# A change to a kernel

A Trainium2 kernel in raw Bass. Each change is traced through the code before it is run; then its result is given, and at the end why.

## The inputs

From the reference program:

~~~python
kernel_name = 'mk_vit_tower_cls_d2_tok_img1024_r4_108501'
~~~

The reference program's inputs, by name, type and shape:

~~~text
x: float32 [8, 1, 512, 256]
cls_tok: float32 [1, 1, 256]
L0_tok_w_qkv: float32 [768, 256]
L0_tok_b_qkv: float32 [768]
L0_tok_w_out: float32 [256, 256]
L0_tok_b_out: float32 [256]
L0_attn_W_alpha_w: float32 [256, 256]
L0_attn_W_alpha_b: float32 [256]
L0_attn_W_B_w: float32 [256, 256]
L0_attn_W_B_b: float32 [256]
L0_attn_W_C_w: float32 [256, 256]
L0_attn_W_C_b: float32 [256]
L0_attn_D_param: float32 [256]
L0_attn_ln_w: float32 [256]
L0_attn_ln_b: float32 [256]
L0_ffn_w1: float32 [1024, 256]
L0_ffn_conv_w: float32 [1024, 1, 3]
L0_ffn_conv_b: float32 [1024]
L0_ffn_w2: float32 [256, 1024]
L1_attn_W_in: float32 [1024, 256]
L1_attn_conv_w: float32 [512, 1, 4]
L1_attn_conv_b: float32 [512]
L1_attn_A_log: float32 [512, 16]
L1_attn_W_dt: float32 [512, 64]
L1_attn_b_dt: float32 [512]
L1_attn_W_B: float32 [16, 256]
L1_attn_W_C: float32 [16, 256]
L1_attn_W_out: float32 [256, 512]
L1_ffn_w_gate: float32 [1024, 256]
L1_ffn_w_up: float32 [1024, 256]
L1_ffn_w_down: float32 [256, 1024]
~~~

## The kernel

This version passes the check below. Parts that the changes do not touch are left out, as marked.

~~~python
from contextlib import ExitStack
import numpy as np
import concourse.bass as bass
from concourse import mybir
F32 = mybir.dt.float32
BF16 = mybir.dt.bfloat16
ALU = mybir.AluOpType
ACT = mybir.ActivationFunctionType
AX_X = mybir.AxisListType.X
RADD = bass.bass_isa.ReduceOp.add
B, S, D = 8, 512, 256
T = S + 1
P = 128
KT = D // P
H, HD = 16, 16
HG = 4
NG = H // HG
QT = S // P
HID = 1024
HT = HID // P
DI, NS, DTR = 512, 16, 64
DT = DI // P
PAIR = 2
# ... lines 24 to 29 left out
BANK = 512
ROWS_MAX = 6 * HD
KROWS = ROWS_MAX + 2
# ... lines 33 to 111 left out
FILLS = {}
for _i, _f in enumerate(plan_fills()):
    if _f:
        FILLS[_f] = (_i % 4, sum(1 for _s, _ in FILLS.values() if _s == _i % 4))
NFILL = [sum(1 for s, _ in FILLS.values() if s == k) for k in range(4)]
# ... lines 117 to 125 left out
def shift_places():
    todo = [(h, t) for h in range(HEADS) for t in range(QT)]
    at = {}
    for s in range(LAG_ST, STEPS):
        for t in range(QT):
# ... lines 131 to 135 left out
VALUES = {LAG_PV + HG * g + t: [(g, t)] for g in range(2, 5) for t in range(QT)}
VALUES.update({n + s: [(g, t) for t in ts] for g, s in ((0, 12), (1, 15)) for n, ts in enumerate(((0,), (1,), (2, 3)))})
VALUES.update({30: [(5, 0)], 31: [(5, 1)], 32: [(5, 2), (5, 3)], 34: [(6, t) for t in range(QT)],
               STEPS - 1: [(7, t) for t in range(QT)]})
# ... lines 140 to 145 stand in the diff
        for t in range(QT):
            if s < HEADS:
                u.append(("S", s, t))
            if t == M_TILE:
# ... lines 150 to 155 left out
def build(nc, x, w, scratch, out):
    with ExitStack() as ctx:
# ... lines 158 to 160 left out
        def signal(name):
            signals.append(ctx.enter_context(nc.semaphore(name)))
            return signals[-1]
# ... lines 164 to 175 left out
        sel = sb("sel", [96, 32], BF16)
        ones96 = sb("ones96", [96, P], BF16)
        bc0 = sb("bc0", [96, PAIR, 32], BF16)
        first = sb("first", [P, PAIR, 32])
        b0 = sb("b0", [P, PAIR, NS, DT])
# ... lines 181 to 184 left out
        ident = sb("ident", [P, P])
# ... lines 186 to 195 left out
        bcp = sb("bcp", [96, PAIR, T + 1], BF16)
        big = sb("big", [P, 2 * (2 * HT * T + 16)])
# ... lines 198 to 210 left out
        W8 = HT * T + 8
# ... lines 212 to 223 left out
        def big_un(p):
            o = p * 2 * W8
            return big[:, o:o + KT * T].rearrange("p (c t) -> p c t", c=KT)
        def big_sq(p):
            o = p * 2 * W8 + KT * T
            return big[:, o:o + KT * T].rearrange("p (c t) -> p c t", c=KT)
        def big4(p, n):
            o = p * 2 * W8 + 2 * KT * T + n * DT * T
            return big[:, o:o + DT * T].rearrange("p (c t) -> p c t", c=DT)
# ... lines 233 to 238 left out
        def mid4(p, n):
            o = p * 4 * DT * T + n * DT * T
            return mid[:, o:o + DT * T].rearrange("p (c t) -> p c t", c=DT)
# ... lines 242 to 244 left out
        def tap(c, k):
            o = 3 * PE_CONV.index(c) + k
            return onorm[:, :, :].rearrange("p g q -> p (g q)")[:, o * P:(o + 1) * P]
        W4 = DT * S
        def st(n, i):
            o = (0, 3)[n] * W4 + i % (3, 2)[n] * W4
            return big[:, o:o + W4].rearrange("p (c t) -> p c t", c=DT)
        def c_row(i):
            o = 5 * W4 + (i % 2) * S
            return big[:, o:o + S]
        def b_row(i):
# ... lines 256 to 262 stand in the diff
            o = s * 2 * BANK + BANK - SPLIT
            return psum[0:rows, o:o + T]
        def flat_slot(name, p):
            s, _ = FILLS[name, p]
            return psum[:, s * 2 * BANK:s * 2 * BANK + BANK]
        def chunk(name, p, c):
            s, _ = FILLS[name, p]
            bank = psum[:, s * 2 * BANK:s * 2 * BANK + len(CHUNKS) * P].rearrange("p (c m) -> p c m", m=P)
            return bank[:, c]
        def unit(key):
            b = UNITS[key] % 3
            return psum[:, b * BANK:(b + 1) * BANK]
        def normed(r):
            if r < NG:
                return onorm[:, r]
            return spare_v[r - 2] if r < NG + 2 else big[:, (r - NG - 2) * S:(r - NG - 1) * S]
        def st_unit(v):
            o = (4 + 2 * (v % 2)) * BANK
            return psum[:, o:o + 2 * BANK].rearrange("p (k q) -> p k q", k=2)
        pv_bank = psum[:, 3 * BANK:4 * BANK]
# ... lines 283 to 291 stand in the diff
        weights_in = ctx.enter_context(nc.semaphore("weights_in"))
        raw_in = ctx.enter_context(nc.semaphore("raw_in"))
        setup_pool = ctx.enter_context(nc.semaphore("setup_pool"))
        setup_dve = ctx.enter_context(nc.semaphore("setup_dve"))
        setup_act = ctx.enter_context(nc.semaphore("setup_act"))
# ... lines 297 to 299 left out
        full = [signal(f"slot{k}_full") for k in range(4)]
# ... lines 301 to 355 left out
        bc_split = signal("bc_split")
# ... lines 357 to 360 left out
        dt_ready = signal("dt_ready")
        dtx_ready = signal("dtx_ready")
        b_spread = signal("b_spread")
        c_spread = signal("c_spread")
# ... lines 365 to 370 stand in the diff
        b_copied = signal("b_copied")
        b_pool = signal("b_pool")
        tail_pool = signal("tail_pool")
        tail_dve = signal("tail_dve")
        y_tail = signal("y_tail")
        scanned = signal("scanned")
        hc_ready = signal("hc_ready")
        y_summed = signal("y_summed")
        gated = signal("gated")
# ... lines 380 to 413 left out
        readers = {}
        for p in range(PAIR):
            for k, name in enumerate(QK_ORDER):
                readers[name, p] = (qk_rest, 12 + k + 1 if p else 3 * k + 1)
            for q in (0, 2, 3, 4):
                readers[f"mean{q}", p] = (ln_centered, ln_of(q, p))
                readers[f"var{q}", p] = (ln_rstd, 2 * PAIR * max(q, 1) + (2 * p if q == 4 else p) + 1)
            for q in range(4):
                readers[f"T{q}", p] = (token_max, 2 * q_of(q, p))
                readers[f"I{q}", p] = (rows_copied, 2 * q_of(q, p) - 1)
                readers[f"S{q}", p] = (rows_copied, 2 * q_of(q, p))
            for c in range(2):
                readers[f"v{c}", p] = (v_ready, 2 * p + c + 1)
                readers[f"a{c}", p] = (alpha_ready, 2 * p + c + 1)
                readers[f"u{c}", p] = (u_ready, 2 * p + c + 1)
                readers[f"c{c}", p] = (h1_part, 2 * p + c + 1)
                readers[f"g{c}", p] = (res_scaled, 2 * p + c + 1)
                readers[f"y{c}", p] = (res_scaled, 2 * PAIR + 2 * p + c + 1)
                readers[f"w{c}", p] = (h3_ready, 3 * p + c + 2)
            for c in range(HT):
                if c in PE_CONV:
                    readers[f"v{c}c", p] = (f_silu, HT * p + c + 1)
                readers[f"f{c}", p] = (f_copied if c in POOL_F else f_dve, tile_count(POOL_F, p, c))
                readers[f"G{c}", p] = (g_copied if c in POOL_G else g_dve, tile_count(POOL_G, p, c))
                readers[f"U{c}", p] = (prod, HT * p + c + 1)
            for c in range(DT):
                readers[f"x{c}", p] = (m_tap, 3 * (DT * p + c) + 3)
# ... lines 441 to 447 stand in the diff
            eng.wait_ge(full[s], n + 1)
        block = ctx.enter_context(nc.Block())
        @block.sync
        def _(sp):
# ... lines 452 to 454 left out
            for n, (_, name) in enumerate(raw_w):
                v = w[name].rearrange("(k p) c -> p k c", p=P)
                sp.dma_start(big[:, n * raw_n:(n + 1) * raw_n].rearrange("p (k c) -> p k c", k=v.shape[1]),
# ... lines 458 to 466 left out
            def turn(i, last):
# ... lines 468 to 496 left out
                def stack_max(m):
                    h0, n = MAX_GROUPS[m]
                    sp.wait_ge(unit_free, UNITS["M", m] + 1)
                    for c in range(2):
                        sp.dma_start(q_stack[ROWS_MAX + c:ROWS_MAX + c + 1, h0 % H:h0 % H + n, :],
                                     nm_rows[0:QT * n, c, :]).then_inc(nm_stacked, 16)
# ... lines 503 to 533 left out
        def _(pe):
# ... lines 535 to 537 left out
            def turn_products(i):
# ... lines 539 to 543 left out
                def fill(name, p, products, rows=P):
                    slot_free(name, p)
                    o = slot(name, p, rows)
                    for a, b in ((0, SPLIT), (SPLIT, T)):
                        for n, (lhs, rhs) in enumerate(products):
                            mm = nc.tensor.matmul(o[:, a:b], lhs, rhs[:, a:b], start=(n == 0),
# ... lines 550 to 557 left out
                def convolve(p, c):
                    slot_free(f"v{c}c", p)
                    o, f = slot(f"v{c}c", p), padded(p, c)
                    for a, b in ((0, SPLIT), (SPLIT, T)):
                        for k in range(3):
                            mm = nc.tensor.matmul(o[:, a:b], tap(c, k), f[:, a + k:b + k], start=(k == 0), stop=(k == 2))
# ... lines 564 to 578 left out
                def token_maxima(q, pairs=range(PAIR)):
                    for p in pairs:
# ... lines 581 to 589 left out
                        for c, (t0, n) in enumerate(CHUNKS):
                            mm = nc.tensor.transpose(chunk(f"T{q}", p, c)[0:n, :], mid1(p, 6)[:, t0:t0 + n], ident[:, :])
                        mm.then_inc(full[FILLS[f"T{q}", p][0]], 1)
                def token_rows(q, pairs=range(PAIR)):
                    for p in pairs:
                        if f"I{q}_{p}" in WARM:
                            warm(f"I{q}", p, WARM[f"I{q}_{p}"])
                        for name, which, step in (("I", 2, q_inverse(q, p)), ("S", 3, q_step(q, p, Q_STEPS[q]))):
# ... lines 598 to 600 left out
                            for c, (t0, n) in enumerate(CHUNKS):
                                mm = nc.tensor.matmul(o[:, t0:t0 + n], tok[0:n, p, which, c:c + 1].broadcast_to([n, P]),
                                                      ident[0:n, 0:n], start=True, stop=True)
                            mm.then_inc(full[FILLS[f"{name}{q}", p][0]], 1)
                def down_project(f, name, wt):
                    for p in range(PAIR):
                        for c in range(KT):
                            slot_free(f"{name}{c}", p)
                        for tiles in (range(DVE_TILES), range(DVE_TILES, HT)):
# ... lines 610 to 613 left out
                            for c in range(KT):
                                o = slot(f"{name}{c}", p)
                                for a, b in ((0, SPLIT), (SPLIT, T)):
                                    for k in tiles:
                                        mm = nc.tensor.matmul(o[:, a:b], wt[:, k, c * P:(c + 1) * P],
# ... lines 619 to 622 left out
                def heads_product(name, p):
                    slot_free(name, p)
                    wt, c = (wq if name[0] == "q" else wk), int(name[1])
                    for k in range(KT):
                        mm = nc.tensor.matmul(flat_slot(name, p), wt[:, k, c * P:(c + 1) * P], xin[:, p, k],
                                              start=(k == 0), stop=(k == KT - 1))
                    mm.then_inc(full[FILLS[name, p][0]], 1)
                def v_product(p, c):
                    slot_free(f"v{c}", p)
                    o = flat_slot(f"v{c}", p).rearrange("p (t e) -> p t e", t=2)
                    for t in range(2):
                        q0 = (2 * c + t) * P
                        for k in range(KT):
                            mm = nc.tensor.matmul(o[:, t], xin[:, p, k, q0:q0 + P], wv[:, k],
# ... lines 637 to 646 left out
                    nc.tensor.matmul(unit(("S", h, t)), q_stack[0:ROWS_MAX, h % H, t * P:(t + 1) * P],
                                                  k_stack[0:ROWS_MAX, h % H, :], start=True, stop=True).then_inc(
                                                      unit_full, 1)
                def shifted(h, t):
# ... lines 651 to 658 left out
                    mm = nc.tensor.matmul(st_unit(v)[:, t % 2], k_stack[0:KROWS, h % H, t * P:(t + 1) * P],
# ... lines 660 to 662 left out
                def values(g, t):
# ... lines 664 to 667 left out
                    for j in range(HG):
                        mm = nc.tensor.matmul(pv_bank[32 * j:32 * j + 32, :], vaug[:, g // NG, t, HG * (g % NG) + j],
# ... lines 670 to 672 left out
                def project_group(p, c, g):
                    mm = nc.tensor.matmul(unit(("O", p, c)), wo[:, g, c * P:(c + 1) * P], normed(NG * p + g),
# ... lines 675 to 677 left out
                for s in range(STEPS):
                    for t in range(QT):
# ... lines 680 to 686 left out
                        if t == M_TILE:
                            for m, (h0, n) in enumerate(MAX_GROUPS):
                                if s == h0 + n:
                                    unit_ready(("M", m))
                                    pe.wait_ge(unit_free, UNITS["S", s - 1, QT - 1] + 1)
                                    nc.tensor.transpose(unit(("M", m))[0:QT * n, 0:P], negmax[:, m % 2, 0:QT * n],
                                                        ident[:, :]).then_inc(unit_full, 1)
# ... lines 694 to 762 left out
                        pe.wait_ge(ln_normed, q_of(3, p))
                    fill("bc", p, [(wbc[:, k], big_un(p)[:, k]) for k in range(KT)], rows=96)
                step_products(1)
                inputs("x", wx, 0)
# ... lines 767 to 774 stand in the diff
                pe.wait_ge(z_silu, DT * PAIR)
                pe.wait_ge(bc_split, 6 * PAIR)
                def spread_row(k, r, o):
                    return nc.tensor.matmul(o, sel[:, r:r + 1].broadcast_to([96, P]), bcp[:, k // NS, 1:T],
                                            start=True, stop=True)
                def spread_b(k):
                    if k:
                        pe.wait_ge(b_copied, k)
                    spread_row(k, k % NS, b_psum).then_inc(b_spread, 1)
                def spread_c(k):
                    if k:
# ... lines 786 to 801 stand in the diff
                        for k in range(DT):
                            mm = nc.tensor.matmul(c_psum[:, PAIR * c:PAIR * c + PAIR], wout[:, k, c * P:(c + 1) * P],
                                                  y0[:, k, :], start=(k == 0), stop=(k == DT - 1))
                    mm.then_inc(w_first_full, 1)
                def project(o, p, c):
                    for k in range(DT):
                        mm = nc.tensor.matmul(o, wout[:, k, c * P:(c + 1) * P], mid4(p, 0)[:, k, 1:T],
                                              start=(k == 0), stop=(k == DT - 1))
                    return mm
                spread_b(0)
                project_first()
                spread_b(1)
                spread_c(0)
# ... lines 815 to 822 stand in the diff
                            pe.wait_ge(w_copied, 1)
                        else:
                            pe.wait_ge(b_copied, NS * PAIR)
# ... lines 826 to 832 stand in the diff
                    else:
                        pe.wait_ge(tail_dve, c - TAIL_DVE + 1)
                    nc.tensor.matmul(y_psum[:, c], ident[:, :], st(1, PAIR * NS - 1)[:, c], start=False,
                                     stop=True).then_inc(y_tail, 1)
# ... lines 837 to 842 left out
                def project_last(c):
                    slot_free(f"w{c}", 1)
                    project(flat_slot(f"w{c}", 1), 1, c).then_inc(full[FILLS[f"w{c}", 1][0]], 1)
                pe.wait_ge(scanned, DT * NS * PAIR)
                mean4(0)
                pe.wait_ge(c_copied, NS * PAIR)
                pe.wait_ge(tail_dve, DT - TAIL_DVE)
                pe.wait_ge(gated, PAIR * DT)
# ... lines 851 to 873 left out
                for s in range(4):
                    pe.wait_ge(full[s], NFILL[s])
                pe.drain().then_inc(pe_done, 1)
            def first_products(turn):
# ... lines 878 to 880 left out
                for name in QK_ORDER:
                    wt, c = (wq if name[0] == "q" else wk), int(name[1])
                    for k in range(KT):
                        mm = nc.tensor.matmul(flat_slot(name, 0), wt[:, k, c * P:(c + 1) * P], xin[:, 0, k],
                                              start=(k == 0), stop=(k == KT - 1))
                    mm.then_inc(full[FILLS[name, 0][0]], 1)
# ... lines 887 to 892 left out
        def _(act):
            def run(o, a, func, **kw):
                return nc.scalar.activation(o, a, func, **kw)
# ... lines 896 to 899 left out
            run(aneg[:, :], vec[:, VEC["alog"]:VEC["alog"] + DT * NS], ACT.Exp).then_inc(setup_act, 1)
            act.wait_ge(setup_dve, SETUP_DVE)
            with act.Fori(0, TURNS) as i:
                act.wait_ge(turn_start, i + 1)
                act.nop(nofuse=True)
                def copy_rows(q, pairs=range(PAIR)):
                    for p in pairs:
                        for n, name in enumerate(("I", "S")):
                            wait_full(act, f"{name}{q}", p)
                            run(mid1(p, 8 + n), slot(f"{name}{q}", p), ACT.Copy).then_inc(rows_copied, 1)
                def round_last(q, p):
                    o, y = mid_bf(p, 5, HT)[:, DVE_TILES:], big8(p, 0)[:, DVE_TILES:]
                    act.wait_ge(pool_scaled, PAIR * (q // 2) + p + 1)
                    run(y, y, ACT.Identity, bias=round_bias[:, 0:1]).then_inc(q_lifted, 1)
                    act.wait_ge(q_lifted, PAIR * (q // 2) + p + 1)
                    run(o, y, ACT.Identity, bias=round_bias[:, 1:2]).then_inc(q_ready, 1)
# ... lines 916 to 943 left out
                def exponentials(h, u):
# ... lines 945 to 950 left out
                    run(probs[:, h // HG % 2, h % HG, 2 * u:2 * u + 2], st_unit(v), ACT.Exp,
                        scale=HD ** -0.5).then_inc(probs_ready, 1)
# ... lines 953 to 957 left out
                def invert_sums(r):
# ... lines 959 to 961 left out
                    run(normed(r), normed(r), ACT.Exp, scale=-1.0).then_inc(l_inverse, 1)
# ... lines 963 to 975 left out
                for p in range(PAIR):
                    act.wait_ge(ln_normed, q_of(0, p))
                    for c in range(KT):
                        run(mid2(p, 1)[:, c], mid2(p, 1)[:, c], ACT.Identity, bias=col("lnb", c),
                                      scale=col("lnw", c)).then_inc(affine, 1)
                act.wait_ge(pads, 4)
                for p in range(PAIR):
                    for c in range(KT):
                        wait_full(act, f"a{c}", p)
                        run(mid2(p, 3)[:, c, 1:T], slot(f"a{c}", p)[:, 1:T], ACT.Sigmoid, bias=col("ba", c)).then_inc(
                            alpha_ready, 1)
                    for c in range(KT):
                        wait_full(act, f"u{c}", p)
                        run(mid2(p, 4)[:, c], slot(f"u{c}", p), ACT.Identity, bias=col("bB", c)).then_inc(u_ready, 1)
# ... lines 990 to 993 left out
                for s in range(PAIR * HT + 5):
                    p, c = divmod(s, HT)
                    if s < PAIR * HT and c in POOL_F:
                        wait_full(act, f"f{c}", p)
                        run(big8(p, 0)[:, c], slot(f"f{c}", p), ACT.Copy).then_inc(f_copied, 1)
                    p, c = divmod(s - 2, HT)
                    if 0 <= p < PAIR and c not in PE_CONV:
                        act.wait_ge(f_pool if c in POOL_F else f_dve, tile_count(POOL_F, p, c))
                        run(big8(p, 1)[:, c], big8(p, 0)[:, c], ACT.Identity, bias=col("cb", c),
                                     scale=col("cw", 3 * c + 1)).then_inc(f_mid, 1)
                    p, c = divmod(s - 5, HT)
                    if 0 <= p < PAIR and c in PE_CONV:
                        wait_full(act, f"v{c}c", p)
                        run(big8(p, 1)[:, c], slot(f"v{c}c", p), ACT.Silu, bias=col("cb", c)).then_inc(f_silu, 1)
                    elif 0 <= p < PAIR:
                        act.wait_ge(f_tap2, tile_count(PE_CONV, p, c))
                        run(big8(p, 1)[:, c], big8(p, 1)[:, c], ACT.Silu).then_inc(f_silu, 1)
# ... lines 1011 to 1015 left out
                def step_inputs(p):
                    for c in range(DT):
                        wait_full(act, f"d{c}", p)
                        run(mid4(p, 2)[:, c], slot(f"d{c}", p), ACT.Identity, bias=col("bdt", c)).then_inc(sp_pre, 1)
                def absolute(p):
                    act.wait_ge(sp_pre, DT * (p + 1))
                    run(mid4(p, 3), mid4(p, 2), ACT.Abs).then_inc(sp_act, 1)
                def exponential(p):
                    act.wait_ge(sp_act, 3 * p + 1)
                    run(mid4(p, 3), mid4(p, 3), ACT.Exp, scale=-1.0).then_inc(sp_act, 1)
                def logarithm(p):
                    act.wait_ge(sp_act, 3 * p + 2)
                    run(big4(p, 0), mid4(p, 3), ACT.Ln, bias=1.0).then_inc(sp_act, 1)
                def first_tap(p, c):
                    wait_full(act, f"x{c}", p)
                    run(mid4(p, 0)[:, c], slot(f"x{c}", p), ACT.Identity, bias=col("mb", c),
                                  scale=col("mw", 4 * c + 3)).then_inc(m_tap0, 1)
                def silu(p, c):
                    act.wait_ge(m_tap, 3 * (DT * p + c) + 3)
                    run(mid4(p, 0)[:, c], mid4(p, 0)[:, c], ACT.Silu).then_inc(m_silu, 1)
                def silu_z(p, c):
                    wait_full(act, f"z{c}", p)
                    run(mid4(p, 1)[:, c], slot(f"z{c}", p), ACT.Silu).then_inc(z_silu, 1)
# ... lines 1039 to 1045 left out
                first_tap(0, 1)
                first_tap(0, 2)
                exponential(1)
                first_tap(0, 3)
# ... lines 1050 to 1055 stand in the diff
                    first_tap(1, c)
                    silu(0, c)
                for c in range(DT):
                    silu_z(0, c)
# ... lines 1060 to 1064 left out
                act.wait_ge(bc_split, 6 * PAIR)
                act.wait_ge(z_silu, DT * PAIR)
                def copy_b(k):
                    if k >= 2:
# ... lines 1069 to 1074 stand in the diff
                        for c in range(DT):
                            j = DT * k + c
# ... lines 1077 to 1085 stand in the diff
                                    copy_b(0)
                                    act.wait_ge(w_first_full, 1)
                                    run(wy0[:, :], c_psum[:, 0:PAIR * KT], ACT.Copy).then_inc(w_first, 1)
                                if k >= 2:
# ... lines 1090 to 1097 stand in the diff
                def rstd4(p):
                    wait_full(act, "var4", p)
                    run(mid1(p, 14), slot("var4", p), ACT.Ln, bias=eps[:, 0:1]).then_inc(ln_rstd, 1)
                    act.wait_ge(ln_rstd, 8 * PAIR + 2 * p + 1)
                    run(mid1(p, 14), mid1(p, 14), ACT.Exp, scale=-0.5).then_inc(ln_rstd, 1)
# ... lines 1103 to 1108 left out
                for s in range(PAIR * HT + 5):
# ... lines 1110 to 1114 left out
                    if s < PAIR * HT and c in POOL_G:
                        wait_full(act, f"G{c}", p)
                        run(big8(p, 0)[:, c], slot(f"G{c}", p), ACT.Copy).then_inc(g_copied, 1)
                    p, c = divmod(s - 2, HT)
                    if 0 <= p < PAIR:
                        act.wait_ge(g_pool if c in POOL_G else g_dve, tile_count(POOL_G, p, c))
                        run(big8(p, 0)[:, c], big8(p, 0)[:, c], ACT.Silu).then_inc(g_silu, 1)
                    p, c = divmod(s - 5, HT)
                    if 0 <= p < PAIR:
# ... lines 1124 to 1126 left out
                        run(mid1(p, 4 + c % 2) if c else mid1(p, 6), big8(p, 1)[:, c], ACT.Abs).then_inc(prod_abs, 1)
# ... lines 1128 to 1134 left out
        def _(dve):
# ... lines 1136 to 1180 left out
            with dve.Fori(0, TURNS) as i:
# ... lines 1182 to 1211 left out
                def scales(q, p):
                    wait_full(dve, f"T{q}", p)
                    m, step, inv, scale, up = (tok[:, p, k] for k in range(5))
# ... lines 1215 to 1290 left out
                    V.tensor_reduce(negmax[:, m % 2, k:k + 1], unit(("S", h, t)), AX_X, ALU.max,
                                    negate=True).then_inc(unit_free, 1)
# ... lines 1293 to 1456 left out
                dve.wait_ge(bc_split, 6 * PAIR)
                V.tensor_tensor(bc0[:, :, :], sel[:, :].unsqueeze(1).broadcast_to([96, PAIR, 32]),
                                bcp[:, :, 0:1].broadcast_to([96, PAIR, 32]), ALU.mult).then_inc(bc_first, 1)
# ... lines 1460 to 1467 left out
                dve.wait_ge(first_copied, 1)
                for p in range(PAIR):
                    V.tensor_tensor(bxc0[:, p], first[:, p, 0:NS], first[:, p, NS:2 * NS], ALU.mult).then_inc(
# ... lines 1471 to 1480 left out
                for p in range(PAIR):
                    V.tensor_tensor(b0[:, p], dx0[:, p].unsqueeze(1).broadcast_to([P, NS, DT]),
                                    first[:, p, 0:NS].unsqueeze(2).broadcast_to([P, NS, DT]), ALU.mult).then_inc(
                                        first_state, 1)
                def spread(k):
                    dve.wait_ge(b_spread, k + 1)
                    if k >= 3:
                        dve.wait_ge(hc_ready, k - 2)
                    m = b_dve(k)
                    dve.wait_ge(dtx_ready, k // NS + 1)
                    V.tensor_tensor(st(0, k)[:, 0:m], mid4(k // NS, 3)[:, 0:m, 1:T],
                                    b_psum.unsqueeze(1).broadcast_to([P, m, S]), ALU.mult).then_inc(b_used, 1)
                def gate(c):
                    dve.wait_ge(y_summed, NS)
                    V.tensor_tensor(mid4(0, 0)[:, c, 1:T], y_psum[:, c], mid4(0, 1)[:, c, 1:T],
                                    ALU.mult).then_inc(gated, 1)
# ... lines 1497 to 1502 left out
                def finish_scan():
                    k = PAIR * NS - 1
                    dve.wait_ge(c_copied, k + 1)
                    dve.wait_ge(y_summed, k - 1)
                    for c in range(TAIL_DVE, DT):
                        dve.wait_ge(scanned, DT * k + c + 1)
                        V.tensor_tensor(st(1, k)[:, c], st(0, k)[:, c], c_psum, ALU.mult).then_inc(tail_dve, 1)
# ... lines 1510 to 1515 left out
                    for n, c in enumerate(TAIL_ORDER):
                        dve.wait_ge(y_tail, n + 1)
                        V.tensor_tensor(mid4(PAIR - 1, 0)[:, c, 1:T], y_psum[:, c], mid4(PAIR - 1, 1)[:, c, 1:T],
                                        ALU.mult).then_inc(gated, 1)
                dve.wait_ge(z_silu, DT * PAIR)
                for p in range(PAIR):
                    V.scalar_tensor_tensor(out=y0[:, :, p], in0=dx0[:, p], scalar=s0[:, p:p + 1],
                                           in1=mid4(p, 1)[:, :, 0], op0=ALU.mult, op1=ALU.mult).then_inc(first_state, 1)
                dve.wait_ge(first_state, PAIR + 6)
                spread(0)
                for k in range(PAIR * NS):
                    p, n = divmod(k, NS)
                    if k and k + 1 < PAIR * NS:
                        spread(k + 1)
                    dve.wait_ge(b_used, k + 1)
                    for c in range(DT):
# ... lines 1532 to 1538 stand in the diff
                        if k == NS + 1:
                            gate(c)
                finish_scan()
                def centre4(p):
                    wait_full(dve, "mean4", p)
# ... lines 1544 to 1553 left out
                add_output(1, 0, flat_slot("w0", 1))
                normalise4(0)
                wait_full(dve, "w1", 1)
                add_output(1, 1, flat_slot("w1", 1))
# ... lines 1558 to 1561 left out
                for s in range(PAIR * HT + 6):
# ... lines 1563 to 1569 left out
                    if s < PAIR * HT and c not in POOL_G:
                        dve.wait_ge(rows_copied, 2 * q_of(2, p))
                        wait_full(dve, f"G{c}", p)
                        V.tensor_tensor(big8(p, 0)[:, c], slot(f"G{c}", p), mid1(p, 9), ALU.mult).then_inc(g_dve, 1)
# ... lines 1574 to 1591 left out
        def _(pool):
            G = nc.gpsimd
            G.memset(ident[:, :], 0.0).then_inc(setup_pool, 1)
            G.memset(sel[:, :], 0.0).then_inc(setup_pool, 1)
# ... lines 1596 to 1603 left out
            G.partition_all_reduce(wtot[:, :], wsum[:, :], P, RADD).then_inc(setup_pool, 1)
            pool.wait_ge(setup_dve, SETUP_DVE)
            with pool.Fori(0, TURNS) as i:
# ... lines 1607 to 1609 left out
                G.memset(k_stack[ROWS_MAX:KROWS, :, :], 1.0).then_inc(pads, 1)
                pool.wait_ge(pads, 1)
                G.memset(vaug[:, :, :, :, HD:32].rearrange("p b k h e -> p (b k h) e"), 1.0).then_inc(pads, 1)
                for k, c in enumerate(QK_PLACE):
                    pool.wait_ge(qk_mid, k + 1)
                    G.tensor_tensor(parts[1][:, 2, c], qkf[:, 1, c], parts[1][:, 1, c], ALU.subtract).then_inc(qk_low, 1)
                for g in range(DVE_NORM):
                    pool.wait_ge(l_inverse, 2 * g + 2)
                    r = normed(g)
                    G.tensor_tensor(lsum[:, :], lsum[:, :], r, ALU.mult).then_inc(o_steps, 1)
                    pool.wait_ge(o_steps, 3 * g + 1)
                    G.tensor_scalar(lsum[:, :], lsum[:, :], -1.0, 2.0, ALU.mult, ALU.add).then_inc(o_steps, 1)
                    G.tensor_tensor(r, osb[:, :], r, ALU.mult).then_inc(o_steps, 1)
                    pool.wait_ge(o_steps, 3 * g + 3)
                    G.tensor_tensor(r, r, lsum[:, :], ALU.mult).then_inc(o_normed, 1)
                for p in range(PAIR):
                    if p == 0:
                        pool.wait_ge(pv_done, NGRP)
                    G.memset(mid2(p, 3)[:, :, 0:1], 0.0).then_inc(pads, 1)
                pool.wait_ge(unit_full, UNITS["O", PAIR - 1, 1] + 1)
                for c in PE_CONV:
                    for k in range(3):
                        G.tensor_scalar(tap(c, k), ident[:, :], col("cw", 3 * c + k), 0.0, ALU.mult, ALU.add).then_inc(
                            taps_ready, 1)
                for p in range(PAIR):
                    for columns in pad_columns(p):
                        G.memset(columns, 0.0).then_inc(taps_ready, 1)
                for p in range(PAIR):
                    pool.wait_ge(rows_copied, 2 * q_of(0, p))
                    for c in POOL_F:
                        pool.wait_ge(f_copied, tile_count(POOL_F, p, c))
                        G.tensor_tensor(big8(p, 0)[:, c], big8(p, 0)[:, c], mid1(p, 9), ALU.mult).then_inc(f_pool, 1)
                for p in range(PAIR):
                    pool.wait_ge(rows_copied, 2 * q_of(1, p) - 1)
                    G.tensor_tensor(
                        big8(p, 0)[:, DVE_TILES:], big8(p, 1)[:, DVE_TILES:],
                        mid1(p, 8).unsqueeze(1).broadcast_to([P, HT - DVE_TILES, T]), ALU.mult).then_inc(pool_scaled, 1)
                for p in range(PAIR):
                    e, u1 = mid4(p, 3), big4(p, 1)
                    pool.wait_ge(sp_round, p + 1)
                    G.tensor_tensor(u1, e, u1, ALU.subtract).then_inc(sp_sum, 1)
                    pool.wait_ge(sp_act, 3 * p + 3)
                    pool.wait_ge(sp_sum, 2 * p + 1)
                    G.tensor_tensor(u1, big4(p, 0), u1, ALU.add).then_inc(sp_sum, 1)
                for p in range(PAIR):
                    pool.wait_ge(dt_ready, p + 1)
                    pool.wait_ge(m_silu, DT * (p + 1))
                    G.tensor_tensor(mid4(p, 3), mid4(p, 2), mid4(p, 0), ALU.mult).then_inc(dtx_ready, 1)
                def spread_pool(k):
                    m = b_dve(k)
# ... lines 1660 to 1667 stand in the diff
                for k in range(PAIR * NS - 1):
                    pool.wait_ge(scanned, DT * (k + 1))
                    pool.wait_ge(c_copied, k + 1)
                    if k >= 2:
                        pool.wait_ge(y_summed, k - 1)
                    G.tensor_tensor(st(1, k), st(0, k), c_row(k).unsqueeze(1).broadcast_to([P, DT, S]), ALU.mult).then_inc(
                        hc_ready, 1)
# ... lines 1675 to 1677 left out
                pool.wait_ge(c_copied, k + 1)
                pool.wait_ge(y_summed, k - 1)
                for c in range(TAIL_DVE):
                    pool.wait_ge(scanned, DT * k + c + 1)
                    G.tensor_tensor(st(1, k)[:, c], st(0, k)[:, c], c_row(k), ALU.mult).then_inc(tail_pool, 1)
                for p in range(PAIR):
                    pool.wait_ge(rows_copied, 2 * q_of(2, p))
                    for c in POOL_G:
                        pool.wait_ge(g_copied, tile_count(POOL_G, p, c))
                        G.tensor_tensor(big8(p, 0)[:, c], big8(p, 0)[:, c], mid1(p, 9), ALU.mult).then_inc(g_pool, 1)
                for p in range(PAIR):
                    pool.wait_ge(rows_copied, 2 * q_of(3, p) - 1)
                    G.tensor_tensor(
                        big8(p, 0)[:, DVE_TILES:], big8(p, 1)[:, DVE_TILES:],
                        mid1(p, 8).unsqueeze(1).broadcast_to([P, HT - DVE_TILES, T]), ALU.mult).then_inc(pool_scaled, 1)
# ... lines 1693 to 1747 left out
~~~

## The check

Each version is built for the chip and then run in the instruction-level simulator with its race detector on. The run must end, and the outputs must be finite and agree with the reference within bounds. A version can fail by a data race, a semaphore race, a deadlock, NaN or inf, wrong values, a read of memory that it has not written, or a refusal by the build. The simulator fills memory that was never written with NaN and refuses most reads of bytes that still belong to an earlier tile. The race detector takes semaphore waits and drains, with what follows from them, as order. Queue order serves between TensorE's matmuls and transposes, except in the row-tile case below; on another engine it does not order a compute instruction's write after an earlier compute instruction's read, whatever the distance. It also counts as data races, when nothing orders them, two engines on one PSUM bank and 32-partition quadrant, reads included; two matmuls from different row tiles of one tiling mode into one bank and quadrant; and two Pool instructions in which different Q7 cores both read or both write the same 16 partitions, the cores being counted from each operand's start partition. A wait on an engine's compute instruction covers its earlier compute instructions. Most reads of SBUF or PSUM bytes last written under another tensor's name are refused, padding included.

## Change 1, to the kernel above

~~~diff
--- before.py
+++ after.py
@@ -140,6 +140,10 @@
 V_LAST = {g: s for s, done in VALUES.items() for g, t in done if t == QT - 1}
 TAIL_DVE = 2
 TAIL_ORDER = (2, 0, 3, 1)
+def by_pe(k):
+    return k % NS > 1 and k < PAIR * NS - 1
+PE_STEPS = [k for k in range(PAIR * NS) if by_pe(k)]
+IN_BANKS = [DT * k + c for k in range(PAIR * NS) for c in range(DT) if not (by_pe(k) and c == DT - 1)]
 def plan_units():
     u = []
     for s in range(STEPS):
@@ -256,7 +260,19 @@
             o = 5 * W4 + 2 * S + (i % 2) * S
             return big[:, o:o + S]
         def b_dve(k):
-            return DT - 1 - k % 2
+            return DT - 2 if by_pe(k) else DT - 1 - k % 2
+        def b_end(k):
+            return DT - 1 if by_pe(k) else DT
+        o_pe = 2 * W8 + 2 * KT * T + 2 * DT * T
+        def dtx_t(p):
+            return big[:, o_pe + p * S:o_pe + (p + 1) * S].rearrange("p (q m) -> p q m", q=QT)
+        b_t = big[:, o_pe + 2 * S:o_pe + 2 * S + PAIR * QT * NS].rearrange("p (b q n) -> p b q n", b=PAIR, q=QT)
+        def diagonal(k):
+            o = (o_pe + 2 * S + PAIR * QT * NS, 6 * W4)[k % 2]
+            return big[:, o:o + S].rearrange("p (q m) -> p q m", q=QT)
+        def decay_pe(k):
+            o = 6 * W4 + (1 + k % 2) * S
+            return big[:, o:o + S]
         psum = ctx.enter_context(nc.psum_tensor("psum", [P, 8 * BANK], F32))
         def slot(name, p, rows=P):
             s, _ = FILLS[name, p]
@@ -283,9 +299,12 @@
         y_psum = psum[:, 0:4 * BANK].rearrange("p (c t) -> p c t", c=DT)
         c_psum = psum[:, 6 * BANK:7 * BANK]
         b_psum = psum[:, 7 * BANK:8 * BANK]
+        c_parts = c_psum.rearrange("p (q m) -> p q m", q=QT)
         def a_psum(j):
-            o = (4 + j % 2) * BANK
+            o = (4 + IN_BANKS.index(j) % 2) * BANK
             return psum[:, o:o + BANK]
+        def decays(j):
+            return a_psum(j) if j in IN_BANKS else decay_pe(j // DT)
         turn_start = ctx.enter_context(nc.semaphore("turn_start"))
         pe_done, act_done, dve_done, pool_done = (
             ctx.enter_context(nc.semaphore(f"{n}_done")) for n in ("pe", "act", "dve", "pool"))
@@ -365,6 +384,11 @@
         bc_first = signal("bc_first")
         first_copied = signal("first_copied")
         first_state = signal("first_state")
+        b_turned = signal("b_turned")
+        dtx_full = signal("dtx_full")
+        dtx_turned = signal("dtx_turned")
+        diagonals = signal("diagonals")
+        bx_full = signal("bx_full")
         decay = signal("decay")
         c_copied = signal("c_copied")
         b_used = signal("b_used")
@@ -441,7 +465,7 @@
                 readers[f"z{c}", p] = (z_silu, DT * p + c + 1)
                 readers[f"d{c}", p] = (sp_pre, DT * p + c + 1)
             readers["bc", p] = (bc_split, 6 * p + 2)
-        readers["first", 0] = (first_copied, 1)
+        readers["first", 0] = (b_turned, 1)
         in_slot = {place: key for key, place in FILLS.items()}
         def wait_full(eng, name, p):
             s, n = FILLS[name, p]
@@ -767,8 +791,14 @@
                 slot_free("first", 0)
                 pe.wait_ge(bc_first, 1)
                 nc.tensor.matmul(flat_slot("first", 0)[:, 0:PAIR * 32], ones96[:, :],
-                                 bc0[:, :, :].rearrange("p b r -> p (b r)"),
-                                 start=True, stop=True).then_inc(full[FILLS["first", 0][0]], 1)
+                                 bc0[:, :, :].rearrange("p b r -> p (b r)"), start=True, stop=True)
+                pe.wait_ge(bc_split, 6 * PAIR)
+                for p in range(PAIR):
+                    for q in range(QT):
+                        o = PAIR * 32 + (QT * p + q) * NS
+                        mm = nc.tensor.matmul(flat_slot("first", 0)[:, o:o + NS], bcp[:, p, 1 + q * P:1 + (q + 1) * P],
+                                              sel[:, 0:NS], start=True, stop=True)
+                mm.then_inc(full[FILLS["first", 0][0]], 1)
                 inputs("x", wx, 1)
                 for p in range(PAIR):
                     inputs("z", wz, p)
@@ -786,16 +816,33 @@
                         pe.wait_ge(c_copied, k)
                     else:
                         pe.wait_ge(w_first, 1)
+                    if k and by_pe(k - 1):
+                        pe.wait_ge(scanned, DT * k)
+                    if k % NS == 2:
+                        pe.wait_ge(dtx_turned, k // NS + 1)
                     spread_row(k, NS + k % NS, c_psum).then_inc(c_spread, 1)
-                def add_y(k):
+                def add_y(k, c):
                     n = k % NS
-                    pe.wait_ge(hc_ready, k + 1)
-                    for c in range(DT):
-                        if n == 0 and k:
-                            pe.wait_ge(gated, c + 1)
-                        mm = nc.tensor.matmul(y_psum[:, c], ident[:, :], st(1, k)[:, c], start=(n == 0),
-                                              stop=(n == NS - 1))
-                    mm.then_inc(y_summed, 1)
+                    if c == 0:
+                        pe.wait_ge(hc_ready, k + 1)
+                    if n == 0 and k:
+                        pe.wait_ge(gated, c + 1)
+                    mm = nc.tensor.matmul(y_psum[:, c], ident[:, :], st(1, k)[:, c], start=(n == 0), stop=(n == NS - 1))
+                    if c == DT - 1:
+                        mm.then_inc(y_summed, 1)
+                def turn_dtx(p, k):
+                    pe.wait_ge(c_copied, k + 1)
+                    pe.wait_ge(dtx_ready, p + 1)
+                    for q in range(QT):
+                        mm = nc.tensor.transpose(c_parts[:, q], mid4(p, 3)[:, DT - 1, 1 + q * P:1 + (q + 1) * P],
+                                                 ident[:, :])
+                    mm.then_inc(dtx_full, 1)
+                def multiply_b(k):
+                    pe.wait_ge(c_copied, k + 1)
+                    pe.wait_ge(diagonals, QT * (PE_STEPS.index(k) + 1))
+                    for q in range(QT):
+                        mm = nc.tensor.matmul(c_parts[:, q], dtx_t(k // NS)[:, q], diagonal(k)[:, q], start=True, stop=True)
+                    mm.then_inc(bx_full, 1)
                 def project_first():
                     pe.wait_ge(first_state, PAIR + 6)
                     for c in range(KT):
@@ -815,8 +862,8 @@
                 for k in range(PAIR * NS):
                     if k + 2 < PAIR * NS:
                         spread_b(k + 2)
-                    if k + 1 < PAIR * NS:
-                        spread_c(k + 1)
+                    if k % NS == 1:
+                        turn_dtx(k // NS, k)
                     if k >= PAIR * NS - 2:
                         c = k - (PAIR * NS - 2)
                         if c:
@@ -826,7 +873,16 @@
                             pe.wait_ge(gated, DT)
                         project(b_psum, 0, c).then_inc(w_full, 1)
                     if k:
-                        add_y(k - 1)
+                        add_y(k - 1, 0)
+                    if k + 1 < PAIR * NS:
+                        spread_c(k + 1)
+                    if k:
+                        add_y(k - 1, 1)
+                        add_y(k - 1, 2)
+                    if by_pe(k + 1):
+                        multiply_b(k + 1)
+                    if k:
+                        add_y(k - 1, 3)
                 for n, c in enumerate(TAIL_ORDER):
                     if c < TAIL_DVE:
                         pe.wait_ge(tail_pool, c + 1)
@@ -1050,6 +1106,8 @@
                 wait_full(act, "first", 0)
                 run(first[:, :, :].rearrange("p b r -> p (b r)"), flat_slot("first", 0)[:, 0:PAIR * 32],
                     ACT.Copy).then_inc(first_copied, 1)
+                run(b_t.rearrange("p b q n -> p (b q n)"),
+                    flat_slot("first", 0)[:, PAIR * 32:PAIR * 32 + PAIR * QT * NS], ACT.Copy).then_inc(b_turned, 1)
                 logarithm(1)
                 nc.scalar.preload_act_table(ACT.Silu)
                 for c in range(DT):
@@ -1069,6 +1127,13 @@
                         act.wait_ge(b_pool, k - 1)
                     act.wait_ge(b_used, k + 1)
                     run(b_row(k), b_psum, ACT.Copy).then_inc(b_copied, 1)
+                def make_diagonal(k):
+                    if k - 2 in PE_STEPS:
+                        act.wait_ge(bx_full, PE_STEPS.index(k - 2) + 1)
+                    for q in range(QT):
+                        run(diagonal(k)[:, q], ident[:, :], ACT.Identity,
+                            scale=b_t[:, k // NS, q, k % NS:k % NS + 1]).then_inc(diagonals, 1)
+                act.wait_ge(b_turned, 1)
                 for p in range(PAIR):
                     for n in range(NS):
                         k = NS * p + n
@@ -1077,9 +1142,13 @@
                             if k == PAIR * NS - 1 and c == DT - 1:
                                 act.wait_ge(w_full, 1)
                                 run(mid1(0, 10)[:, 1:T], b_psum, ACT.Copy).then_inc(w_copied, 1)
-                            if j >= 2:
-                                act.wait_ge(scanned, j - 1)
-                            run(a_psum(j), mid4(p, 2)[:, c, 1:T], ACT.Exp,
+                            if j in IN_BANKS:
+                                r = IN_BANKS.index(j)
+                                if r >= 2:
+                                    act.wait_ge(scanned, IN_BANKS[r - 2] + 1)
+                            elif k - 2 in PE_STEPS:
+                                act.wait_ge(scanned, DT * (k - 1))
+                            run(decays(j), mid4(p, 2)[:, c, 1:T], ACT.Exp,
                                          scale=aneg[:, c * NS + n:c * NS + n + 1]).then_inc(decay, 1)
                             if c == 1:
                                 if k == 0:
@@ -1090,8 +1159,13 @@
                                     act.wait_ge(hc_ready, k - 1)
                                 act.wait_ge(c_spread, k + 1)
                                 run(c_row(k), c_psum, ACT.Copy).then_inc(c_copied, 1)
+                                if n == 1:
+                                    act.wait_ge(dtx_full, p + 1)
+                                    run(dtx_t(p), c_parts, ACT.Copy).then_inc(dtx_turned, 1)
                             if c == (1 if k else 2) and k + 1 < PAIR * NS:
                                 copy_b(k + 1)
+                        if by_pe(k + 1):
+                            make_diagonal(k + 1)
                 def squares4(p):
                     act.wait_ge(ln_centered, ln_of(4, p))
                     run(mid2(p, 2), mid2(p, 0), ACT.Square).then_inc(ln_squared, 1)
@@ -1532,7 +1606,11 @@
                         dve.wait_ge(decay, DT * k + c + 1)
                         if c == b_dve(k):
                             dve.wait_ge(b_pool, k + 1)
-                        V.tensor_tensor_scan(st(0, k)[:, c], a_psum(DT * k + c), st(0, k)[:, c], b0[:, p, n, c:c + 1],
+                        bx = st(0, k)[:, c]
+                        if c >= b_end(k):
+                            dve.wait_ge(bx_full, PE_STEPS.index(k) + 1)
+                            bx = c_psum
+                        V.tensor_tensor_scan(st(0, k)[:, c], decays(DT * k + c), bx, b0[:, p, n, c:c + 1],
                                              ALU.mult, ALU.add).then_inc(scanned, 1)
                         if k == 0 and c == 1:
                             spread(1)
@@ -1660,8 +1738,8 @@
                     if k >= 3:
                         pool.wait_ge(hc_ready, k - 2)
                     pool.wait_ge(b_copied, k + 1)
-                    G.tensor_tensor(st(0, k)[:, m:DT], mid4(k // NS, 3)[:, m:DT, 1:T],
-                                    b_row(k).unsqueeze(1).broadcast_to([P, DT - m, S]), ALU.mult).then_inc(b_pool, 1)
+                    G.tensor_tensor(st(0, k)[:, m:b_end(k)], mid4(k // NS, 3)[:, m:b_end(k), 1:T],
+                                    b_row(k).unsqueeze(1).broadcast_to([P, b_end(k) - m, S]), ALU.mult).then_inc(b_pool, 1)
                 pool.wait_ge(dtx_ready, PAIR)
                 spread_pool(0)
                 spread_pool(1)
~~~

### Trace

1. The hunks, in order.
- `by_pe`, `PE_STEPS` (k = 2..15, 18..30), `IN_BANKS` (all j except c = 3 of those steps).
- `b_dve`, `b_end`; new views in `big`: `dtx_t`, `b_t`, `diagonal`, `decay_pe`.
- `c_parts` (bank 6 as [128,4,128]); `a_psum` alternates banks 4/5 by rank in `IN_BANKS`; `decays`.
- Five new semaphores.
- Slot "first" is freed by `b_turned`.
- PE: eight more matmuls into slot "first".
- PE: new waits in `spread_c`; `add_y` split by c; `turn_dtx`, `multiply_b` write bank 6.
- PE loop reordered, two hunks.
- ACT: copy into `b_t`; `make_diagonal`; decay waits; copy into `dtx_t`.
- DVE: the c = 3 scan reads `c_psum` on PE steps.
- Pool: `spread_pool` ends at `b_end(k)`.

2. Offsets in `big`, in floats. W8 = 4112, W4 = 2048, row length 2·(2·8·513+16) = 16448. `st(0,·)` is 0..6144, `st(1,·)` 6144..10240, `c_row` 10240..11264, `b_row` 11264..12288. Odd `diagonal` is 12288..12800, `decay_pe` 12800..13824. `o_pe` = 8224+2052+4104 = 14380: `dtx_t` 14380..15404, `b_t` 15404..15532, even `diagonal` 15532..16044. All disjoint and below 16448.

3. Does the early `b_t` write hit live data? `big4(1,n)` starts at 10276+2052n: n = 0 ends at 12328, n = 1 at 14380. `b_t` lies in the range of `big4(1,2)`, which no printed line uses. The earlier `big8(1,1)` readers finish before the layer norm that `fill("bc", ...)` waits on through `ln_normed`, and the copy follows that fill by `wait_full(act, "first", 0)`. Odd `diagonal` and `decay_pe` overlap `big4(1,1)`, written by Pool as `u1`. Their first writes come at k ≥ 2, after `copy_b(1)` waits `b_pool`-free on `b_used`, and after `copy_b(2)` waits `b_pool` ≥ 1; Pool issues that behind `pool.wait_ge(dtx_ready, PAIR)`, which follows `dt_ready` for both p. The lines producing `dt_ready` are left out.

4. Slot "first". Columns 64..192 receive `bcp[:, p, tokens]ᵀ · sel[:, 0:16]`, [128,16] each, bf16 operands on 96 partitions, each `start=True`. The Trainium skill, PSUM — Partial Sum Buffer, states that such a matmul clears bits and not data, so columns 0..64 survive. Could the added `pe.wait_ge(bc_split, 6 * PAIR)` hang? DVE waits the same value before raising `bc_first`, which PE has just awaited. The increment on the last matmul covers all nine. Both ACT copies precede `b_turned` ≥ 1, the new freeing condition.

5. Values. `multiply_b`: out[m,t] = Σ dtx_t[s,m]·diag[s,t] = dtx[m,t]·b_t[t], with `diag = ident·b_t` per partition. `b_t[t, p, q, n]` = Σ_r bcp[r,p,1+qP+t]·sel[r,n], the same sum `spread_row(k, k % NS, ...)` forms. `dtx_t` is the fp32 transpose of channel 3, tokens 1+qP onward. Channel coverage on a PE step: DVE 0:2, Pool 2:3, PE 3. On other steps DVE 0:3 or 0:2, Pool up to 4. Complete.

6. Bank 6 by hand.
- k = 0: `spread_c(1)` waits `c_copied` ≥ 1.
- k = 1: `turn_dtx` waits `c_copied` ≥ 2, so the copy of C(1) is done. ACT waits `dtx_full` ≥ 1 and copies. `spread_c(2)` waits `dtx_turned` ≥ 1. `multiply_b(2)` waits `c_copied` ≥ 3.
- DVE scan (2,3) waits `bx_full` ≥ 1, raises `scanned` to 12.
- k = 2: `spread_c(3)` waits `scanned` ≥ 12, which is that scan.
- k = 15: `spread_c(16)` waits `scanned` ≥ 64. k = 17: `turn_dtx(1,17)` waits `c_copied` ≥ 18, and `spread_c(17)` precedes it in PE order; step 16 has no scan on bank 6.
- k = 30: `spread_c(31)` waits `scanned` ≥ 124; `finish_scan` reads `c_psum` after `c_copied` ≥ 32.
No two engines meet on the bank.

7. Diagonals. `make_diagonal(k)` rewrites the buffer read by `multiply_b(k-2)` and waits `bx_full` for it. For k = 18, the last even reader is `multiply_b(14)`, awaited transitively through `c_spread` of 15 and later, since a wait on PE covers its earlier instructions. For k = 19, reader 15 is covered by `c_spread` ≥ 17. `multiply_b(k)` waits 4·(index+1) on `diagonals`: k = 2 gives 4, k = 18 gives 60. `dtx_t(p)` is ordered for PE by `dtx_turned`; `b_t` for ACT by `act.wait_ge(b_turned, 1)`.

8. Decay buffers. Ranks: j = 0..10 give r = 0..10, j = 12 gives r = 11 (bank 5), previous user r = 9, j = 9, wait `scanned` ≥ 10. Right. `decay_pe(k)` waits `scanned` ≥ 4(k−1), the scan (k−2,3). For k = 18, the last reader of that parity is scan (14,3); decay (18,0) has waited on scans of step 17. Scan operands on PE steps: decay in SBUF, `c_psum` the one PSUM tensor. The Trainium skill, PSUM — Partial Sum Buffer, allows VectorE one PSUM tensor input, which holds on both kinds of step.

9. New write: scan (k,3) writes `st(0,k)[:,3]` without an earlier spread into it. The last reader is Pool's hc of k−3. `spread(k)` waits `hc_ready` ≥ k−2 on DVE earlier in the queue. The region is written by the scan before Pool reads it after `scanned` ≥ 4(k+1).

10. Cycles? Steady step k. ACT order: decay 0, decay 1, copy C(k), `copy_b(k+1)`, decay 2, decay 3, diagonal(k+1). PE trip k−1: `spread_b(k+1)`, `add_y(k-2,0)`, `spread_c(k)`, `multiply_b(k)`.
- `multiply_b(k)` needs diagonal(k), issued at the end of ACT step k−1 after `bx_full` of k−2, and C(k) copied.
- Copy C(k) needs `c_spread` k+1, `hc_ready` ≥ k−1, decays (k,0), (k,1), which need scans (k−1,1), (k−1,2). None needs `multiply_b(k)`.
- `spread_c(k)` needs scan (k−1,3): `bx_full` of k−1 from trip k−2, decay (k−1,3) from ACT step k−1, and `spread(k)` before it on DVE: `b_spread` ≥ k+1 from trip k−2, `hc_ready` ≥ k−2.
- `copy_b(k+1)` needs `b_used` ≥ k+2, from `spread(k+1)` at the head of DVE step k, needing `spread_b(k+1)`, first in trip k−1, and `b_pool` ≥ k.
- `add_y(k-2,0)` needs hc(k−2): scans of k−2, `y_summed` ≥ k−3 from trip k−3.
Pool's interleaving of `spread_pool` after hc is partly left out.

11. Boundaries. k = 1: `turn_dtx` sits after `spread_b(3)`, which needs `b_copied` ≥ 3, that is `copy_b(2)`. ACT step 1 order at c = 1: copy C(1), then `act.wait_ge(dtx_full, p + 1)`, then `copy_b(k + 1)` = `copy_b(2)`. So ACT blocks on `dtx_full` ≥ 1 before issuing `copy_b(2)`. PE trip k = 1 begins with `spread_b(3)`: `pe.wait_ge(b_copied, k)` with k = 3. `b_copied` counts `copy_b(0)`, `copy_b(1)`, `copy_b(2)`; the value 3 needs `copy_b(2)`. `turn_dtx(0, 1)`, the only source of `dtx_full` = 1, comes after that wait on PE's queue. PE waits on ACT, ACT waits on PE.

12. Correction to step 10: `spread_b(k+1)` is issued in trip k−1 and waits `b_copied` ≥ k+1, that is `copy_b(k)` from ACT step k−1. Thus trip 1 issues `spread_b(3)` and needs `copy_b(2)` from ACT step 1, as counted in step 11. Check with trip 0: `spread_b(2)` waits ≥ 2; `copy_b(0)` at k = 0, c = 1 and `copy_b(1)` at c = 2 give 2. In step 1 `b_copied` stands at 2 when ACT reaches the `dtx_full` wait. The same shift bites in steady state: trip k needs `copy_b(k+1)` at ACT step k, c = 1, which is reachable there because no PE work of trip k precedes it. Only the n == 1 wait closes a loop.

13. Weighing. Offsets, bank 6 hand-overs and values close. The cycle at k = 1, `spread_b(3)` waiting `b_copied` ≥ 3 ahead of `turn_dtx`, and `dtx_full` ≥ 1 awaited ahead of `copy_b(2)`, holds on every schedule in the first turn. A race before that point on `b_t` or bank 6 was not found. The run is expected to hang.

Verdict before the run: it deadlocks (chance of passing: 4 in 100).

### Result

The version deadlocked.

~~~text
DeadlockException: Deadlock detected!
simulate(): machine quiescent with 9 timeline(s) still parked — deadlock:
  Core 0: ACT waits for PE, PE waits for ACT.
  The program has branches, so an instruction said to be still to come may never run.
  Core 0: ACT is stuck at I-5519 (Activation, kernel.py:951): dtx_full (Sem191) is 0 and must be >= 1. PE I-1852 (Matmult, kernel.py:837) would add 1, but comes 5 instructions after I-1846, where PE is stuck; 3 more instructions would add to it.
  Core 0: PE is stuck at I-1846 (Matmult, kernel.py:808): b_copied (Sem198) is 2 and must be >= 3. ACT I-5501 (Activation, kernel.py:951) adds 1 on each pass of its loop, and ACT is stuck in that loop at I-5519; 31 more instructions would add to it.
  Core 0: PL is stuck at I-7820 (TensorTensor, kernel.py:1741): b_copied (Sem198) is 2 and must be >= 3. ACT I-5501 (Activation, kernel.py:951) adds 1 on each pass of its loop, and ACT is stuck in that loop at I-5519; 31 more instructions would add to it.
  Core 0: DVE is stuck at I-6982 (EventSemaphore, just before kernel.py:1613): decay (Sem195) is 6 and must be >= 7. ACT I-5498 (Activation, kernel.py:951) adds 1 on each pass of its loop, and ACT is stuck in that loop at I-5519; 127 more instructions would add to it.
  Core 0: SP is stuck at I-240 (EventSemaphore, just before kernel.py:478): q_ready (Sem164) is 4 and m
~~~

## Trying a fix

Step 11 found this fault: ACT is parked on `dtx_full` 0 of 1 and PE on `b_copied` 2 of 3, the `spread_b(3)` wait ahead of `turn_dtx(0, 1)`. Pool and DVE wait on ACT; SP's line is cut. Trip 17 has the same order. Putting `turn_dtx` first cures both.

~~~diff
--- before.py
+++ after.py
@@ -861,8 +861,8 @@
                 spread_c(0)
                 for k in range(PAIR * NS):
+                    if k % NS == 1:
+                        turn_dtx(k // NS, k)
                     if k + 2 < PAIR * NS:
                         spread_b(k + 2)
-                    if k % NS == 1:
-                        turn_dtx(k // NS, k)
                     if k >= PAIR * NS - 2:
                         c = k - (PAIR * NS - 2)
~~~

`turn_dtx(0, 1)` needs only `c_copied` 2, fed by trip 0's `spread_c(1)`; ACT then reaches `copy_b(2)`, for which `spread_b(2)` was already issued. The same holds at 17. No count or buffer changes, and bank 6 keeps its hand-overs. The remaining risk is a fault that the hang hid: a left-out user of the range of `dtx_t` and `b_t`, or Pool's partly hidden loop order. The printed waits of later steps close no cycle, so passing is likelier. Chance of passing: 80 in 100.

The patched version passed the check.

The run confirms that the cycle is gone at k = 1 and at k = 17; the patched version was not run on a chip. The patch cures the fault and gives up no overlap: `spread_b(3)` and `spread_b(19)` wait for copies that ACT issues behind the `dtx_t` copy anyway. The forecast's "needs only `c_copied` 2" is false: `turn_dtx(0, 1)` also has `pe.wait_ge(dtx_ready, p + 1)`, which Pool's work before its scan loop satisfies.

## Why change 1 failed

The rule that decides the case comes from the code: each engine issues its queue in order, so a wait blocks everything behind it, including the increment that the other engine needs. The wait on `b_copied` also stands in the passing kernel, where no ACT wait on work of the same PE trip preceded `copy_b(k + 1)`. A chip would hang as well (not run); the Trainium skill, Debugging Trainium Hangs, lists unsatisfiable semaphore waits as a cause of hangs.

The trace in hindsight. Step 11 decided it, with the right values. Step 10 is right that `b_spread` ≥ k+1 comes from trip k−2, where `spread_b(k)` is issued; it omitted `spread_b`'s own wait on `b_copied`, which step 12 supplied: the value k+1 needs `copy_b(0)` to `copy_b(k)`, the last of them in ACT step k−1. Step 3 rested on left-out lines for `dt_ready`, step 10 on Pool's partly left-out order; the patched version leaves those lines unchanged and passed, which settles both for the check.

To carry over. When a new wait is inserted into one engine's loop, list the increments that engine still owes after the wait, and check whether the producing engine waits on any of them, directly or through another engine, before it reaches the instruction that satisfies the new wait; run this for the special trips such as n == 1.
